# A change to a kernel

A Trainium2 kernel in raw Bass. Each change is traced through the code before it is run; then its result is given, and at the end why.

## The inputs

From the reference program:

~~~python
kernel_name = 'mk_cond_seq_d4_seqx_r8_6e42ae'
~~~

The reference program's inputs, by name, type and shape:

~~~text
x: float32 [32, 32, 256]
itok_B_1_2: int32 [32]
itok_B_17_1546: int32 [32]
_lenS: int32 [32]
L0_cond_W_down: float32 [3, 256, 128]
L0_cond_b_down: float32 [3, 128]
L0_cond_W_up: float32 [3, 128, 256]
L0_cond_b_up: float32 [3, 256]
L0_cond_gamma: float32 [3, 256]
L0_cond_beta: float32 [3, 256]
L1_cond_Wq: float32 [256, 256]
L1_cond_Wk: float32 [256, 256]
L1_cond_Wv: float32 [256, 256]
L1_cond_Wp: float32 [256, 256]
L1_cond_bp: float32 [256]
L1_cond_cW1: float32 [256, 1024]
L1_cond_cb1: float32 [1024]
L1_cond_cW2: float32 [1024, 256]
L1_cond_cb2: float32 [256]
L1_cond_mW1: float32 [512, 1024]
L1_cond_mb1: float32 [1024]
L1_cond_mW2: float32 [1024, 256]
L1_cond_mb2: float32 [256]
L2_cond_W_down: float32 [3, 256, 128]
L2_cond_b_down: float32 [3, 128]
L2_cond_W_up: float32 [3, 128, 256]
L2_cond_b_up: float32 [3, 256]
L2_cond_gamma: float32 [3, 256]
L2_cond_beta: float32 [3, 256]
L3_cond_W_down: float32 [3, 256, 128]
L3_cond_b_down: float32 [3, 128]
L3_cond_W_up: float32 [3, 128, 256]
L3_cond_b_up: float32 [3, 256]
L3_cond_ln_w: float32 [3, 256]
L3_cond_ln_b: float32 [3, 256]
~~~

## The kernel

This version passes the check below. Parts that the changes do not touch are left out, as marked.

~~~python
from contextlib import ExitStack
import concourse.bass as bass
from concourse import mybir
F32 = mybir.dt.float32
F32R = mybir.dt.float32r
I32 = mybir.dt.int32
U32 = mybir.dt.uint32
ALU = mybir.AluOpType
ACT = mybir.ActivationFunctionType
X_AXIS = mybir.AxisListType.X
P = 128
B, S, D = 32, 32, 256
N = B * S
R = 3
KD = D // P
# ... lines 16 to 19 left out
WB = P // S
WIN = N // P
MESSY = (4, 5)
FULL = WIN - len(MESSY)
PASSES = FULL + 2 * len(MESSY)
ORDER = {0: (0, 1, 2, 3, 6, 7, 4, 5), 2: tuple(range(WIN)), 3: tuple(range(WIN))}
HALF_FULL = 4
LN_EPS = 1e-5
# ... lines 28 to 38 stand in the diff
def full_column(c):
    return c if c < MESSY[0] else c - len(MESSY)
def row_column(c):
    return FULL + c - MESSY[0] if c in MESSY else full_column(c)
# ... lines 43 to 46 left out
def place_of(layer, c):
    return ORDER[layer].index(c)
def like_done(layer, c):
    return 1 + sum((d in MESSY) == (c in MESSY) for d in ORDER[layer][:place_of(layer, c)])
def passes_of(layer):
    return [(c, column) for c in ORDER[layer] for column in role_columns(c)]
def pass_of(layer, c):
    return [n for n, (d, _) in enumerate(passes_of(layer)) if d == c]
def plan():
    steps = [("order",), ("chunk_vecs",), ("fold_transpose", 0), ("fold_transpose", 1), ("vectors",), ("fold", 0, 0), ("load", 0, 0),
             ("fold", 0, 1), ("fold_low", 0)]
    first = (("up0", 1), ("center0", 2), ("down0", 0), ("load0", -1), ("turn0", 3))
    last_a = (("down2", 0), ("down3", 2), ("center2", 1), ("finish3", 4))
    last_b = (("load2", -1), ("up2", 0), ("turn2", 1), ("up3", 2))
    def tick0(t):
        for name, late in first:
            if 0 <= t - late < WIN:
                steps.append((name[:-1], 0, ORDER[0][t - late]))
    for t in range(7):
        tick0(t)
        if t == 0:
            steps.append(("rest",))
        if t == 2:
            steps.append(("seq_vecs",))
        if t in (2, 4):
            steps.append(("fold", 1, t // 4))
        if t == 5:
            steps.append(("fold_low", 1))
    steps.extend([("split", 0)])
    tick0(7)
    steps.extend([("project", 0)])
    tick0(8)
    steps.extend([("scores", 0)])
    tick0(9)
    steps.extend([("probs", 0), ("values", 0)])
    tick0(10)
# ... lines 83 to 89 stand in the diff
        steps.append(("hidden", 1, j))
        if j in (1, 4):
            steps.append(("weights", 6 + (j == 4)))
    steps.extend([("outer", 1, 0), ("weights", 8)])
    for j in range(JT):
        steps.append(("hidden", 2, j))
# ... lines 96 to 115 left out
def build(nc, a, out):
    steps = plan()
    with ExitStack() as ctx:
        at = [(nc.sbuf_base + 31) // 32 * 32]
        def place(name, shape, dt, offset=None):
            size = 4
            for n in shape[1:]:
                size *= n
            size = (size + 31) // 32 * 32
            if offset is None:
                offset = at[0]
                at[0] += size
            return nc.alloc_sbuf_tensor_at(name, shape, dt, offset=offset)
        def sem(name):
            return ctx.enter_context(nc.semaphore(name))
        bank = [ctx.enter_context(nc.psum_tensor(f"bank{b}", [P, 512], F32)) for b in range(8)]
# ... lines 132 to 135 left out
        same = place("same", [B, B], F32)
# ... lines 137 to 142 left out
        at[0] = max(at[0], scratch + 4 * KD * HALF)
# ... lines 144 to 147 left out
        part_col = place("part_col", [P, 1], F32)
# ... lines 149 to 167 left out
        over = place("over", [P, FULL], F32)
        chunk_role = place("chunk_role", [P, PASSES], F32)
# ... lines 170 to 184 left out
        rest_seat = place("rest_seat", [B, WB], F32)
        rest_values = place("rest_values", [B, 4], F32)
        from_row_i = place("from_row_i", [P, WIN], U32)
        rest_role = place("rest_role", [P, 2 * WB], F32)
        token_role_i = place("token_role_i", [P, 2], U32)
        codes = place("codes", [P, B], F32)
# ... lines 191 to 198 stand in the diff
        wdA = [place(f"wdA{i}", [P, KD, P], F32) for i in range(WSLOTS)]
        wuA = [place(f"wuA{i}", [P, D], F32) for i in range(WSLOTS)]
        wdB = [place(f"wdB{i}", [P, KD, P], F32) for i in range(WSLOTS)]
        wuB = [place(f"wuB{i}", [P, D], F32) for i in range(WSLOTS)]
# ... lines 203 to 227 left out
        cw1_at = at[0]
        cw1 = [place(f"cw1_{x}", [P, KD, HID], F32R) for x in "hl"]
        cw2_at = at[0]
        cw2 = [place(f"cw2_{x}", [P, JT, D], F32R) for x in "hl"]
        mw2 = [place(f"mw2_{x}", [P, JT, D], F32R, cw1_at + n * 4 * JT * D) for n, x in enumerate("hl")]
        ao = [[place(f"ao{h}_{x}", [P, KD, HALF], F32R) for x in "hl"] for h in range(2)]
# ... lines 234 to 241 stand in the diff
        x_tok = [place(f"x_tok{i}", [P, D], F32) for i in range(TSLOTS)]
        y_T = place("y_T", [P, KD, HALF], F32, at[0])
        wT = {w: place(f"wT_{w}", [P, KD, D], F32) for w in "qkv"}
        wqk = [place(f"wqk_{x}", [P, KD, D], F32R) for x in "hl"]
        wvp = [place(f"wvp_{x}", [P, KD, D], F32R) for x in "hl"]
# ... lines 247 to 256 left out
        at[0] = early
# ... lines 258 to 261 left out
        at[0] = max(at[0], early_end)
        ids_in = sem("ids_in")
        vectors_in = sem("vectors_in")
# ... lines 265 to 270 left out
        bu_in = sem("bu_in")
        bu_late_in = sem("bu_late_in")
# ... lines 273 to 276 left out
        constants = sem("constants")
# ... lines 278 to 286 left out
        chunk_vecs_ready = sem("chunk_vecs_ready")
# ... lines 288 to 301 left out
        role_hot_ready = sem("role_hot_ready")
        chunk_vecs_ps = sem("chunk_vecs_ps")
        seq_hot_ready = sem("seq_hot_ready")
        seq_vecs_ps = sem("seq_vecs_ps")
        seq_vecs_ready = sem("seq_vecs_ready")
# ... lines 307 to 312 left out
        xA_ready = sem("xA_ready")
# ... lines 314 to 324 left out
        normA_ready = sem("normA_ready")
# ... lines 326 to 362 left out
        def chain_bank(layer, c):
            if layer == 0:
                return 4 + place_of(0, c) % 3
            if layer == 2:
                return 4 + c % 2
            return 6 + c % 2 if c < 6 else 2 + c % 2
# ... lines 369 to 378 left out
        def half_of(phase):
            lo, width = PHASES[phase]
# ... lines 381 to 404 left out
        def _(sp):
            sp.dma_start(roles_i[:, :], a["itok_B_1_2"].partition_broadcast(P)).then_inc(ids_in, 16)
            sp.dma_start(role_col_i[:, 0:1], a["itok_B_1_2"].rearrange("(b o) -> b o", o=1)).then_inc(ids_in, 16)
            sp.dma_start(role_col_i[:, 1:2], a["itok_B_17_1546"].rearrange("(b o) -> b o", o=1)).then_inc(ids_in, 16)
# ... lines 409 to 412 left out
            def piece(p):
                slot, _ = filling(p)
                src, view, _ = pieces[p]
                if p == 1:
                    sp.wait_ge(wT_ps, 2)
                elif p == 2:
                    sp.wait_ge(fold_ps, KD)
                elif p > 2:
                    sp.wait_ge(w_ready, p - STAGE + 1)
                sp.dma_start(view(slot), src).then_inc(stage_in[slot], 16)
# ... lines 423 to 425 left out
            def adapter_weights(layer, n):
                c, column = passes_of(layer)[n]
                if layer == 3:
                    slot, down, up, done = n % WSLOTS, wdB, wuB, wB_in
                    if n >= WSLOTS:
                        sp.wait_ge(upB_ps, place_of(3, passes_of(3)[n - WSLOTS][0]) + 1)
                else:
                    i = n + (PASSES if layer else 0)
                    slot, down, up, done = i % WSLOTS, wdA, wuA, wA_in
                    if i >= WSLOTS:
                        user, m = (0, i - WSLOTS) if i - WSLOTS < PASSES else (2, i - WSLOTS - PASSES)
                        sp.wait_ge(upA_ps, lane_a(user, passes_of(user)[m][0]) + 1)
                r = role[column]
                sp.dma_start(down[slot][:, :, :],
                             a[down_w[layer]].rearrange("r (k p) n -> r p k n", p=P)[bass.ds(r, 1), :, :, :]
# ... lines 441 to 457 stand in the diff
                sp.dma_start(table[name][:, :, :], a[w].partition_broadcast(P)).then_inc(tables_in, 16)
            piece(2)
            piece(3)
            for n in range(WSLOTS):
# ... lines 462 to 469 left out
        def _(pe):
            read = [None] * 8
            def take(b, done, value):
                if read[b]:
                    pe.wait_ge(*read[b])
                read[b] = (done, value)
            def split_matmul(dst, w, x, first, last):
                pe.matmul(dst, w[0], x[0], start=first, stop=False)
                pe.matmul(dst, w[0], x[1], start=False, stop=False)
# ... lines 479 to 484 stand in the diff
            def find_order():
                pe.wait_ge(sorts_ready, 1)
                take(1, rows_in_ready, 1)
                pe.matmul(bank[1][:, 0:FULL], seat[:, :], rows_of[:, :], start=True, stop=True).then_inc(order_ps, 1)
            def rest():
                pe.wait_ge(rest_sorts_ready, 1)
                pe.wait_ge(spread_ready, 1)
                take(0, rest_ready, 1)
                pe.matmul(bank[0][:, 0:4], seat2[:, :], rest_values[:, :], start=True, stop=True)
                pe.matmul(bank[0][:, 8:8 + 2 * WB], spread[:, 0, :], sorts[:, 16:24],
# ... lines 495 to 513 stand in the diff
                pe.matmul(bank[6][:, 0:B], spread[:, 1, :], sorts[:, :], start=True, stop=True).then_inc(codes_ps, 1)
            def fold_transpose(part):
                pe.wait_ge(constants, 1)
                for n, (slot, half) in ((0, (0, 0)), (1, (0, 1))) if part == 0 else ((2, (1, 0)),):
                    pe.wait_ge(stage_in[slot], 32)
                    take(2 + n, wT_ready, n + 1)
# ... lines 520 to 524 left out
            def fold(n, m):
# ... lines 526 to 529 left out
                for t in range(KD):
                    moving = wT[right][:, t, :] if right else tiled(1)[:, KD + t, :]
                    mm = pe.matmul(bank[2 * n + 1][:, m * D:(m + 1) * D], wT[left][:, t, m * P:(m + 1) * P],
                                   moving, start=(t == 0), stop=(t == KD - 1))
                if m == KD - 1:
                    mm.then_inc(fold_ps, 1)
# ... lines 536 to 550 stand in the diff
                    x, wd, w_in, turns, done = zB[c % XSLOTS], wdB, wB_in, pass_of(3, c), downB_ps
                else:
                    i = lane_a(layer, c)
                    if layer == 2:
                        take(b, *zB_done(c))
                    pe.wait_ge(xA_ready, i + 1)
# ... lines 557 to 565 left out
                for part, n in enumerate(turns):
                    pe.wait_ge(w_in[n % WSLOTS], 32 * (n // WSLOTS + 1))
                    for k in range(KD):
                        mm = pe.matmul(bank[b][:, D + part * P:D + (part + 1) * P], wd[n % WSLOTS][:, k, :], x[:, k, :],
                                       start=False, stop=(k == KD - 1), skip_group_check=True)
                mm.then_inc(done, 1)
            def up(layer, c):
# ... lines 573 to 580 left out
                for part, n in enumerate(turns):
                    mm = pe.matmul(dst, h[:, part, :], wu[n % WSLOTS][:, :], start=False, stop=(n == turns[-1]),
                                   skip_group_check=True)
                mm.then_inc(done, 1)
            def turn(layer, c):
# ... lines 586 to 588 left out
                pe.wait_ge(normA_ready, i + 1)
# ... lines 590 to 592 left out
            def values(h):
                pe.wait_ge(fold_ready, 2)
                pe.wait_ge(x1_split, h + 1)
                for q in range(2):
                    take(2 + q, values_ready, 2 * h + q + 1)
                    for n in (2 * q, 2 * q + 1):
                        for k in range(KD):
                            mm = split_matmul(bank[2 + q][:, n % 2 * D:(n % 2 + 1) * D],
                                              [v[:, k, n * P:(n + 1) * P] for v in x1], [v[:, k, :] for v in wvp],
                                              k == 0, k == KD - 1)
                    mm.then_inc(values_ps, 1)
            def pair(base, w, x, done, read_by, h):
                for m in range(KD):
                    take(base + m, read_by, KD * h + m + 1)
                    for k in range(KD):
                        mm = split_matmul(bank[base + m][:, :], [v[:, k, m * P:(m + 1) * P] for v in w],
                                          [v[:, k, :] for v in x], k == 0, k == KD - 1)
                    mm.then_inc(done, 1)
# ... lines 611 to 614 left out
            def scores(h):
                pe.wait_ge(y_ready, KD * (h + 1))
                take(SCORE_BANKS[h], dots_copied, h + 1)
                for n in range(G):
                    for k in range(KD):
                        mm = pe.matmul(bank[SCORE_BANKS[h]][:, n * P:(n + 1) * P], y_T[:, k, n * P:(n + 1) * P],
                                       x1T[:, k, h * HALF + n * P:h * HALF + (n + 1) * P],
                                       start=(k == 0), stop=(k == KD - 1))
                mm.then_inc(scores_ps, 1)
            def mix(h):
                pe.wait_ge(values_ready, 2 * (h + 1))
                pe.wait_ge(probs_ready, h + 1)
                for m in range(KD):
                    take(m, ao_ready, KD * h + m + 1)
                    for n in range(G):
                        mm = pe.matmul(bank[m][:, n * P:(n + 1) * P], values_tok[h][:, n, m * P:(m + 1) * P],
                                       probs_T[:, n, :], start=True, stop=True)
                    mm.then_inc(mix_ps, 1)
            def hidden(phase, j):
# ... lines 634 to 644 left out
                for k, (v, kk) in enumerate(x):
                    mm = split_matmul(bank[b][:, 0:PHASES[phase][1]], [u[:, k, j * P:(j + 1) * P] for u in w],
                                      [u[:, kk, cols] for u in v], k == 0, k == len(x) - 1)
                mm.then_inc(hidden_ps, 1)
            def outer(phase, part):
# ... lines 650 to 658 left out
                for q in range(JT // 2) if phase < 3 else (part,):
                    tiles = (2 * q, 2 * q + 1)
                    pe.wait_ge(g_ready, phase * JT + tiles[-1] + 1)
                    for m in range(KD):
                        for k in tiles:
                            mm = split_matmul(bank[m][:, 0:width], [v[:, k, m * P:(m + 1) * P] for v in w],
                                              [v[:, k, 0:width] for v in g], k == 0, k == JT - 1)
                        if k == JT - 1:
                            mm.then_inc(outer_ps, 1)
            do = {"vectors": vectors, "order": find_order, "rest": rest, "chunk_vecs": chunk_vectors, "seq_vecs": seq_vectors,
# ... lines 669 to 671 left out
            for name, *args in steps:
                if name in do:
                    do[name](*args)
        @block.scalar
        def _(act):
            act.wait_ge(constants, 2)
            act.activation(gelu_first[:, :], part_col[:, :], ACT.Gelu)
            act.wait_ge(ids_in, 48)
# ... lines 680 to 689 stand in the diff
                         bank[5][:, 0:PER_ROLE * FULL]).then_inc(chunk_vecs_ready, 1)
            def seq_vectors():
                act.wait_ge(seq_vecs_ps, 1)
                act.copy(seq_vecs[:, :, :].rearrange("p v c -> p (v c)"),
                         bank[0][:, 0:PER_ROLE * 2 * WB]).then_inc(seq_vecs_ready, 1)
            def vectors():
                act.wait_ge(vectors_ps, 1)
                act.copy(vecs[:, :], bank[0][:, 0:ROWS]).then_inc(vectors_ready, 1)
            def fold_transpose(part):
                for n, w in ((0, "q"), (1, "k")) if part == 0 else ((2, "v"),):
                    act.wait_ge(wT_ps, n + 1)
                    act.copy(wT[w][:, :, :].rearrange("p t n -> p (t n)"), bank[2 + n][:, :]).then_inc(wT_ready, 1)
            def fold(n, m):
# ... lines 703 to 705 left out
                act.copy((wqk, wvp)[n][0][:, :, :].rearrange("p k n -> p (k n)"), bank[2 * n + 1][:, :]).then_inc(fold_high, 1)
            def load(layer, c):
                if layer:
                    return
                n = place_of(0, c)
                act.wait_ge(xT_ps, n + 1)
# ... lines 712 to 718 stand in the diff
                    if c >= XSLOTS:
                        act.wait_ge(upB_ps, c - XSLOTS + 1)
                    dst, done, raw = hB[c % XSLOTS], hB_ready, hB_raw
                else:
# ... lines 723 to 727 left out
                kind = (0, 2, 3).index(layer)
                if c not in MESSY:
                    act.activation(dst[:, 0, :], bank[chain_bank(layer, c)][:, D:D + P], ACT.Gelu,
                                   bias=chunk_vecs[:, BD[kind], full_column(c):full_column(c) + 1]).then_inc(done, 1)
# ... lines 732 to 737 left out
            def turn0(c):
                if c in MESSY:
                    return
                act.wait_ge(normA_T_ps, place_of(0, c) + 1)
# ... lines 742 to 764 left out
            def project(h):
                if h:
                    act.wait_ge(scores_ps, h)
                for m in range(KD):
                    act.wait_ge(project_ps, KD * h + m + 1)
                    act.copy(y_T[:, m, :], bank[PROJECT_BANKS[h] + m][:, :]).then_inc(y_ready, 1)
# ... lines 771 to 774 left out
            def mix(h):
                for m in range(KD):
                    act.wait_ge(mix_ps, KD * h + m + 1)
                    act.activation(ao[h][0][:, m, :], bank[m][:, :], ACT.Identity,
                                   bias=vecs[:, BP + m:BP + m + 1]).then_inc(ao_high, 1)
# ... lines 780 to 791 left out
            def outer(phase, part):
                if phase < 2:
                    if phase:
                        act.wait_ge(outer_ps, 2 * KD)
                    for m in range(KD):
                        act.wait_ge(cms_full_ready, KD * phase + m + 1)
                        act.copy(cms[phase][0][:, m, :], cms_full[:, m, :]).then_inc(cms_high, 1)
            do = {"vectors": vectors, "chunk_vecs": chunk_vectors, "seq_vecs": seq_vectors, "fold_transpose": fold_transpose, "fold": fold,
# ... lines 800 to 806 left out
        def _(dve):
            own = [0]
            def link(ins):
                own[0] += 1
                ins.then_inc(dve_own, 1)
                dve.wait_ge(dve_own, own[0])
            def then(ins):
                own[0] += 1
                ins.then_inc(dve_own, 1)
# ... lines 816 to 823 stand in the diff
                dve.scalar_tensor_tensor(out=role_row_of[:, :], in0=low_row[:, :], scalar=float(R),
                                         in1=tok_col[:, :], op0=ALU.mult, op1=ALU.add)
                dve.tensor_scalar(lower[:, :], count_row[0:B, :], part_col[0:B, 0:1], None, ALU.is_lt)
                dve.wait_ge(ids_in, 48)
                then(dve.tensor_scalar(roles[:, :], roles_i[:, :], 0.0, float(R - 1), ALU.max, ALU.min))
# ... lines 829 to 851 left out
                link(dve.scalar_tensor_tensor(out=is_full[:, :], in0=fours[0:B, R:R + 1], scalar=range_of[:, 0:1],
                                              in1=range_of[:, 1:2], op0=ALU.add, op1=ALU.is_lt))
                dve.tensor_scalar(rows_of[:, :], window_of[:, :], is_full[:, 0:1], row_col[0:B, 0:1],
                                  ALU.mult, ALU.mult).then_inc(sorts_ready, 1)
                link(dve.tensor_scalar(over[:, :], count_row[:, 0:FULL], bounds[:, 1:2], None, ALU.is_ge))
# ... lines 857 to 864 stand in the diff
                                  ALU.add).then_inc(rows_in_ready, 1)
                link(dve.tensor_scalar(hot_col[:, :], chunk_role[:, 0:FULL], role_row_of[:, 0:1], None, ALU.is_equal))
                dve.tensor_copy(hot[:, 0:MESSY[0], :], hot_col[:, 0:MESSY[0]].unsqueeze(2)
                                .to_broadcast([P, MESSY[0], P])).then_inc(hot_ready, 1)
            def sort_rest():
                link(dve.tensor_tensor(taken[:, :], bounds[0:B, 1:R + 1], bounds[0:B, 0:R], ALU.subtract))
                link(dve.scalar_tensor_tensor(out=left[:, :], in0=taken[:, :], scalar=-float(WB), in1=counts[0:B, 0:R],
                                              op0=ALU.mult, op1=ALU.add))
                link(dve.tensor_scalar(big[:, :], left[:, :], float(WB), None, ALU.is_ge))
                dve.tensor_tensor(left_big[:, :], left[:, :], big[:, :], ALU.mult)
                dve.tensor_scalar(offset[:, 0:1], left[:, 1:2], big[:, 0:1], None, ALU.mult)
                link(dve.tensor_scalar(left_last[:, :], left[:, 1:2], big[:, 2:3], None, ALU.mult))
                dve.tensor_scalar(offset[:, 1:2], left[:, 0:1], left_big[:, 0:1], left_big[:, 2:3], ALU.subtract, ALU.add)
                then(dve.tensor_scalar(offset[:, 2:3], left[:, 1:2], left_last[:, 0:1], left[:, 0:1],
                                       ALU.subtract, ALU.add))
                then(dve.tensor_tensor(back[:, :], range_of[:, 0:1], range_of[:, 1:2], ALU.subtract))
                then(dve.tensor_tensor(offset_pick[:, :], offset[:, :], role_of[:, :], ALU.mult))
                then(dve.scalar_tensor_tensor(out=rest_index[:, :], in0=back[:, :], scalar=float(WB),
                                              in1=counts[0:B, R:R + 1], op0=ALU.mult, op1=ALU.add))
                then(dve.tensor_reduce(offset_of[:, :], offset_pick[:, :], X_AXIS, ALU.add))
                link(dve.scalar_tensor_tensor(out=rest_place[:, :], in0=is_full[:, :], scalar=float(4 * B),
                                              in1=rest_index[:, :], op0=ALU.mult, op1=ALU.add))
                link(dve.tensor_scalar(sorts[:, 16:24], count_row[0:B, 0:2 * WB], offset_of[:, 0:1], rest_place[:, 0:1],
                                       ALU.subtract, ALU.is_equal))
                dve.tensor_reduce(rest_window[:, :], sorts[:, 16:24].rearrange("p (w j) -> p w j", j=WB), X_AXIS, ALU.add)
                link(dve.tensor_reduce(rest_seat[:, :], sorts[:, 16:24].rearrange("p (w j) -> p j w", j=WB), X_AXIS, ALU.add))
                dve.tensor_copy(seat2[:, :].rearrange("p (w s) -> p w s", s=S),
                                rest_seat[:, :].unsqueeze(2).to_broadcast([B, WB, S]))
                dve.tensor_scalar(rest_values[:, 0:2], rest_window[:, :], row_col[0:B, 0:1], None, ALU.mult)
                dve.tensor_scalar(rest_values[:, 2:4], rest_window[:, :], role_col[:, 0:1], None,
                                  ALU.mult).then_inc(rest_sorts_ready, 1)
            def rest():
                dve.wait_ge(rest_ps, 1)
                dve.tensor_scalar(from_row_i[:, FULL:WIN], bank[0][:, 0:2], tok_col[:, 0:1], None,
                                  ALU.add).then_inc(rest_rows_ready, 1)
                link(dve.tensor_scalar(rest_role[:, :], bank[0][:, 8:8 + 2 * WB], 0.0, float(R - 1), ALU.max, ALU.min))
# ... lines 901 to 908 stand in the diff
                                  ALU.not_equal).then_inc(rest_ready, 1)
                link(dve.tensor_scalar(hot_rest[:, :], rest_role[:, :], role_row_of[:, 0:1], None, ALU.is_equal))
                dve.tensor_copy(hot[:, MESSY[0]:MESSY[1] + 1, :].rearrange("p w (j s) -> p (w j) s", s=S),
                                hot_rest[:, :].unsqueeze(2).to_broadcast([P, 2 * WB, S]))
                dve.tensor_copy(hot[:, MESSY[1] + 1:WIN, :], hot_col[:, MESSY[0]:FULL].unsqueeze(2)
                                .to_broadcast([P, FULL - MESSY[0], P])).then_inc(hot_ready, 1)
            def sort_codes():
                dve.tensor_scalar(full_window[:, :], window_of[:, :], is_full[:, 0:1], None, ALU.mult)
                link(dve.tensor_scalar(full_seat[:, :], count_row[0:B, 0:WB], in_four[:, 0:1], None, ALU.is_equal))
                for lo, first, n in ((0, 0, 4), (24, 4, 2)):
                    ins = dve.tensor_tensor(sorts[:, lo:lo + WB * n].rearrange("p (w j) -> p w j", j=WB),
                                            full_window[:, first:first + n].unsqueeze(2).to_broadcast([B, n, WB]),
                                            full_seat[:, :].unsqueeze(1).to_broadcast([B, n, WB]), ALU.mult)
                ins.then_inc(code_sorts_ready, 1)
            def targets():
# ... lines 924 to 930 left out
            def first_bias():
                dve.wait_ge(bu_in, 16)
                dve.tensor_copy(bu_high[:, 0, :], bu_rows[:, 0, :]).then_inc(bu_high_ready, 1)
                dve.wait_ge(bu_high_ready, 1)
                dve.scalar_tensor_tensor(out=bu[:, 0, :], in0=bu_high[:, 0, :].bitcast(F32), scalar=low_row[:, 0:1],
                                         in1=bu_rows[:, 0, :], op0=ALU.mult, op1=ALU.add).then_inc(bu_ready, 1)
            def fold(n):
                dve.wait_ge(fold_high, n + 1)
                w = (wqk, wvp)[n]
                dve.tensor_tensor(w[1][:, :, :].rearrange("p k n -> p (k n)"), bank[2 * n + 1][:, :],
                                  w[0][:, :, :].rearrange("p k n -> p (k n)").bitcast(F32),
                                  ALU.subtract).then_inc(fold_ready, 1)
            def late_biases():
                dve.wait_ge(bu_late_in, 2 * 16)
                dve.tensor_copy(bu_high[:, 1:R, :], bu_rows[:, 1:R, :]).then_inc(bu_high_ready, 1)
                dve.wait_ge(bu_high_ready, 2)
                dve.scalar_tensor_tensor(out=bu[:, 1:R, :], in0=bu_high[:, 1:R, :].bitcast(F32),
                                         scalar=low_row[:, 0:1], in1=bu_rows[:, 1:R, :],
                                         op0=ALU.mult, op1=ALU.add).then_inc(bu_late_ready, 1)
# ... lines 950 to 960 left out
            def moments(y, st, mv, var, k, done):
                link(dve.bn_stats(st[:, k, :], y))
                link(dve.bn_aggr(mv[:, k, :], st[:, k, :]))
                dve.tensor_scalar(var[:, k, 0:1], mv[:, k, 1:2], LN_EPS, None, ALU.add).then_inc(done, 1)
            role = {}
            def load(layer, c):
# ... lines 967 to 971 left out
                dve.tensor_scalar(xA[i % XSLOTS][:, :, :], x1T[:, :, c * P:(c + 1) * P], 0.0, 1.0,
                                  ALU.max, ALU.min).then_inc(xA_ready, 1)
            def down(layer, c):
# ... lines 975 to 983 left out
                dve.tensor_tensor(h, h, keep[:, c - MESSY[0], :, :].rearrange("p k j -> p (k j)").unsqueeze(2)
                                  .to_broadcast([P, 2 * WB, S]), ALU.mult).then_inc(done, 1)
            def turn(layer, c):
# ... lines 987 to 989 left out
                if layer == 0:
                    if c == MESSY[0]:
                        dve.wait_ge(seq_vecs_ready, 1)
# ... lines 993 to 1012 left out
            def center(layer, c):
# ... lines 1014 to 1018 left out
                dve.tensor_scalar(yA[k][:, :], bank[chain_bank(layer, c)][:, 0:D], mvA[:, k, 0:1], rstdA[:, k, 1:2],
                                  ALU.subtract, ALU.mult).then_inc(normA_ready, 1)
            def finish(layer, c):
# ... lines 1022 to 1035 left out
                dve.scalar_tensor_tensor(out=yB[k][:, :], in0=bank[chain_bank(3, c)][:, 0:D], scalar=mvB[:, k, 0:1],
                                         in1=gamma, op0=ALU.subtract, op1=ALU.mult).then_inc(normB_ready, 1)
                dve.wait_ge(normB_ready, c + 1)
                dve.scalar_tensor_tensor(out=yB[k][:, :], in0=yB[k][:, :], scalar=rstdB[:, k, 1:2],
                                         in1=beta, op0=ALU.mult, op1=ALU.add).then_inc(out_ready, 1)
            def split(h):
                dve.wait_ge(x1_window, KD * (HALF_FULL if h == 0 else FULL))
# ... lines 1043 to 1049 left out
                dve.tensor_tensor(x1[1][:, :, :], src, x1[0][:, :, :].bitcast(F32), ALU.subtract).then_inc(x1_split, 1)
            def scores(h):
                dve.wait_ge(scores_ps, h + 1)
                for q in range(WB):
                    lo, hi = S * q, S * (q + 1)
# ... lines 1055 to 1059 left out
                dve.tensor_tensor(dots[:, :, :], dots[:, :, :], peak[:, :].unsqueeze(2).to_broadcast([P, G, S]),
                                  ALU.subtract).then_inc(dots_ready, 1)
            def soften(h):
# ... lines 1063 to 1069 left out
                else:
                    dve.wait_ge(constants, 3)
                for q in range(WB):
                    lo, hi = S * q, S * (q + 1)
                    ins = dve.transpose(probs_T[lo:hi, :, lo:hi], probs[lo:hi, :, :])
                ins.then_inc(probs_ready, 1)
            def mix(h):
                for m in range(KD):
                    dve.wait_ge(ao_high, KD * h + m + 1)
                    dve.scalar_tensor_tensor(out=ao[h][1][:, m, :], in0=bank[m][:, :],
                                             scalar=vecs[:, BP + m:BP + m + 1], in1=ao[h][0][:, m, :].bitcast(F32),
                                             op0=ALU.add, op1=ALU.subtract).then_inc(ao_ready, 1)
            def hidden(phase, j):
                n, width = phase * JT + j, PHASES[phase][1]
                dve.wait_ge(g_high, n + 1)
                dve.tensor_tensor(g[1][:, j, 0:width], g_full[n % 2][:, 0:width], g[0][:, j, 0:width].bitcast(F32),
                                  ALU.subtract).then_inc(g_ready, 1)
                if n < FULL:
                    role[n] = dve.value_load(chunk_role_i[0:1, n:n + 1], min_val=0, max_val=R - 1)
            def outer(phase, part):
# ... lines 1090 to 1092 left out
                if phase < 2:
                    if phase:
                        dve.wait_ge(sum_ready, KD)
                    for m in range(KD):
                        dve.wait_ge(outer_ps, KD * phase + m + 1)
                        dve.tensor_tensor(cms_full[:, m, :].rearrange("p (b s) -> p b s", s=S),
                                          bank[m][:, :].rearrange("p (b s) -> p b s", s=S),
                                          target[:, m, h * (B // 2):(h + 1) * (B // 2)].unsqueeze(2).to_broadcast([P, B // 2, S]),
                                          ALU.add).then_inc(cms_full_ready, 1)
                    for m in range(KD):
                        dve.wait_ge(cms_high, KD * phase + m + 1)
                        dve.tensor_tensor(cms[h][1][:, m, :], cms_full[:, m, :], cms[h][0][:, m, :].bitcast(F32),
                                          ALU.subtract).then_inc(cms_ready, 1)
                else:
                    lo, width = PHASES[phase]
                    dve.wait_ge(sum_ready, KD * (lo // HALF + 1))
                    for m in range(KD):
                        dve.wait_ge(outer_ps, KD * phase + m + 1)
                        part = x1T[:, m, lo:lo + width]
                        dve.scalar_tensor_tensor(out=part, in0=bank[m][:, 0:width],
# ... lines 1113 to 1120 stand in the diff
            for name, *args in steps:
                if name in do:
                    do[name](*args)
        @block.gpsimd
        def _(pool):
            own = [0]
            def link(ins):
                own[0] += 1
                ins.then_inc(pool_own, 1)
                pool.wait_ge(pool_own, own[0])
            link(pool.memset(ident[:, :], 0.0))
            link(pool.memset(bu_rows[:, :, :], 0.0))
            pool.affine_select(out=ident[:, :], in_=ident[:, :], compare_op=ALU.not_equal, fill=1.0, base=0,
                               pattern=[[-1, P]], channel_multiplier=1).then_inc(constants, 1)
            def iota(dst, pattern, base=0, mult=0):
                return pool.iota(dst, pattern, base=base, channel_multiplier=mult,
                                 allow_small_or_imprecise_dtypes=True)
            iota(count_row[:, :], [[1, B]])
# ... lines 1139 to 1144 stand in the diff
            pool.memset(bounds[:, R:R + 1], float(FULL))
            iota(part_col2[:, :], [[0, 1]], P, 1)
            pool.memset(power[:, :], -0.5).then_inc(constants, 1)
            for row, w, n in ((BP, "L1_cond_bp", KD), (CB1, "L1_cond_cb1", JT), (CB2, "L1_cond_cb2", KD),
                              (MB1, "L1_cond_mb1", JT), (MB2, "L1_cond_mb2", KD)):
                pool.dma_start(vec_rows[row:row + n, :], a[w].rearrange("(n p) -> n p", p=P)).then_inc(mlp_vectors_in, 16)
            def weights(p):
# ... lines 1152 to 1154 left out
                pool.tensor_tensor(parts[1], view(slot), parts[0].bitcast(F32), ALU.subtract).then_inc(w_ready, 1)
# ... lines 1156 to 1161 left out
            def find_order():
                pool.wait_ge(rows_in_ready, 1)
                for c in ORDER[0][0:FULL]:
                    gather(c)
                    if c == 3:
                        pool.memset(probs_T[:, :, :], 0.0).then_inc(constants, 1)
            def rest():
# ... lines 1169 to 1171 left out
            def fold_low(n):
# ... lines 1173 to 1198 left out
            def outer(phase, part):
                if phase < 2:
                    for m in range(KD):
                        pool.wait_ge(cms_full_ready, KD * phase + m + 1)
                        half = x1T[:, m, phase * HALF:(phase + 1) * HALF]
                        pool.tensor_tensor(half, half, cms_full[:, m, :], ALU.add).then_inc(sum_ready, 1)
            do = {"order": find_order, "rest": rest, "fold_low": fold_low, "weights": weights, "up": up, "finish": finish, "outer": outer}
# ... lines 1206 to 1225 left out
~~~

## The check

Each version is built for the chip and then run in the instruction-level simulator with its race detector on. The run must end, and the outputs must be finite and agree with the reference within bounds. A version can fail by a data race, a semaphore race, a deadlock, NaN or inf, wrong values, a read of memory that it has not written, or a refusal by the build. The simulator fills memory that was never written with NaN and refuses most reads of bytes that still belong to an earlier tile.

## Change 1, to the kernel above

~~~diff
--- before.py
+++ after.py
@@ -28,11 +28,12 @@
 SCALE = float(D) ** -0.5
 BD, GAMMA0, BETA0, GAMMA2, BETA2 = (0, 1, 2), 3, 5, 7, 9
 PER_ROLE = 11
-BP = 0
+BP = PER_ROLE * R
 CB1, CB2 = BP + KD, BP + KD + JT
 MB1, MB2 = CB2 + KD, CB2 + KD + JT
 ROWS = MB2 + KD
 XSLOTS, YSLOTS, WSLOTS, TSLOTS = 3, 4, 4, 8
+LOAD_BANKS = (2, 2, 1, 2, 1, 2, 1, 2)
 PROJECT_BANKS, SCORE_BANKS = (0, 4), (2, 7)
 PHASES = ((0, HALF), (HALF, HALF), (0, HALF), (HALF, HALF // 2), (HALF + HALF // 2, HALF // 2))
 STAGE = 3
@@ -83,7 +84,7 @@
     steps.extend([("split", 1), ("mix", 0), ("project", 1), ("weights", 0), ("values", 1), ("weights", 1),
                   ("scores", 1), ("probs", 1), ("weights", 2), ("weights", 3)])
     steps.extend([("hidden", 0, j) for j in range(4)])
-    steps.extend([("mix", 1), ("codes",)])
+    steps.extend([("codes",), ("mix", 1)])
     steps.extend([("hidden", 0, j) for j in range(4, 8)])
     steps.extend([("weights", 4), ("outer", 0, 0), ("weights", 5)])
     for j in range(JT):
@@ -191,8 +192,15 @@
         keep = place("keep", [P, 2, 2, WB], F32)
         vecs = place("vecs", [P, ROWS], F32)
         chunk_vecs = place("chunk_vecs", [P, PER_ROLE, FULL], F32)
-        role_hot = place("role_hot", [R, FULL], F32)
-        seq_hot = place("seq_hot", [R, 2 * WB], F32)
+        third_row = place("third_row", [P, PER_ROLE + 1], F32)
+        past_third = place("past_third", [P, PER_ROLE + 1], F32)
+        third_mask = place("third_mask", [P, PER_ROLE], F32)
+        third_of = place("third_of", [P, 1], F32)
+        row_role = place("row_role", [P, 1], F32)
+        role_hot = place("role_hot", [PER_ROLE * R, FULL], F32)
+        role_pick = place("role_pick", [PER_ROLE * R, PER_ROLE, FULL], F32)
+        seq_hot = place("seq_hot", [PER_ROLE * R, 2 * WB], F32)
+        seq_pick = place("seq_pick", [PER_ROLE * R, PER_ROLE, 2 * WB], F32)
         seq_vecs = place("seq_vecs", [P, PER_ROLE, 2 * WB], F32)
         target = place("target", [P, KD, B], F32)
         stage = [place(f"stage{i}", [P, HID], F32) for i in range(STAGE)]
@@ -234,8 +242,7 @@
         bu_at = at[0] - 2 * 4 * KD * HALF
         bu_rows = place("bu_rows", [P, R, D], F32, bu_at)
         bu_high = place("bu_high", [P, R, D], F32R, bu_at + 4 * R * D)
-        role_rows = place("role_rows", [R, PER_ROLE, P], F32, at[0])
-        vec_rows = place("vec_rows", [ROWS, P], F32, at[0] + 4 * PER_ROLE * P)
+        vec_rows = place("vec_rows", [ROWS, P], F32, at[0])
         g = [place(f"g_{x}", [P, JT, HALF], F32R) for x in "hl"]
         g_full = [place(f"g_full{i}", [P, HALF], F32) for i in range(2)]
         early = at[0]
@@ -441,17 +448,16 @@
                              .rearrange("r p k n -> (r p) k n")).then_inc(done[slot], 16)
                 sp.dma_start(up[slot][:, :],
                              a[up_w[layer]][bass.ds(r, 1), :, :].rearrange("r p n -> (r p) n")).then_inc(done[slot], 16)
+            sp.wait_ge(constants, 1)
+            for m, w in enumerate(("L0_cond_b_up", "L2_cond_b_up", "L3_cond_b_up")):
+                sp.dma_start(bu_rows[0:2 * R, m, :],
+                             a[w].unsqueeze(0).to_broadcast([2, R, D])).then_inc(bu_late_in if m else bu_in, 16)
             sp.wait_ge(chunks_ready, 1)
             for n in range(PASSES):
                 if n == FULL:
                     sp.wait_ge(rest_roles_ready, 1)
                 load_role(passes_of(0)[n][1])
                 adapter_weights(0, n)
-                if n == 0:
-                    sp.wait_ge(constants, 1)
-                    for m, w in enumerate(("L0_cond_b_up", "L2_cond_b_up", "L3_cond_b_up")):
-                        sp.dma_start(bu_rows[0:2 * R, m, :],
-                                     a[w].unsqueeze(0).to_broadcast([2, R, D])).then_inc(bu_late_in if m else bu_in, 16)
                 if n in (4, 7):
                     piece((4, 7).index(n))
             for name, w in (("gamma3", "L3_cond_ln_w"), ("beta3", "L3_cond_ln_b")):
@@ -479,6 +485,7 @@
                 return pe.matmul(dst, w[1], x[0], start=False, stop=last)
             def vectors():
                 pe.wait_ge(constants, 1)
+                pe.wait_ge(vectors_in, (3 + 4 * KD) * 16)
                 pe.wait_ge(mlp_vectors_in, 5 * 16)
                 take(0, vectors_ready, 1)
                 pe.transpose(bank[0][:, 0:ROWS], vec_rows[:, :], ident[0:ROWS, 0:ROWS]).then_inc(vectors_ps, 1)
@@ -495,19 +502,15 @@
                           start=True, stop=True).then_inc(rest_ps, 1)
             def chunk_vectors():
                 pe.wait_ge(role_hot_ready, 1)
-                pe.wait_ge(vectors_in, 7 * 16)
+                pe.wait_ge(vectors_in, (3 + 4 * KD) * 16)
                 take(5, chunk_vecs_ready, 1)
-                for v in range(PER_ROLE):
-                    mm = pe.matmul(bank[5][:, v * FULL:(v + 1) * FULL], role_rows[:, v, :], role_hot[:, :],
-                                   start=True, stop=True)
-                mm.then_inc(chunk_vecs_ps, 1)
+                pe.matmul(bank[5][:, 0:PER_ROLE * FULL], vec_rows[0:PER_ROLE * R, :],
+                          role_pick[:, :, :].rearrange("p v c -> p (v c)"), start=True, stop=True).then_inc(chunk_vecs_ps, 1)
             def seq_vectors():
                 pe.wait_ge(seq_hot_ready, 1)
                 take(0, seq_vecs_ready, 1)
-                for v in range(PER_ROLE):
-                    mm = pe.matmul(bank[0][:, v * 2 * WB:(v + 1) * 2 * WB], role_rows[:, v, :], seq_hot[:, :],
-                                   start=True, stop=True)
-                mm.then_inc(seq_vecs_ps, 1)
+                pe.matmul(bank[0][:, 0:PER_ROLE * 2 * WB], vec_rows[0:PER_ROLE * R, :],
+                          seq_pick[:, :, :].rearrange("p v c -> p (v c)"), start=True, stop=True).then_inc(seq_vecs_ps, 1)
             def codes_sorted():
                 pe.wait_ge(code_sorts_ready, 1)
                 take(6, codes_ready, 1)
@@ -536,15 +539,17 @@
             def load(layer, c):
                 if layer:
                     return
-                b = chain_bank(0, c)
+                b = LOAD_BANKS[place_of(0, c)]
                 n = place_of(0, c)
-                take(b, normA_ready, n + 1)
+                take(b, xA_ready, n + 1)
                 pe.wait_ge(x_in[n], 16)
                 for m in range(KD):
                     tr = pe.transpose(bank[b][:, m * P:(m + 1) * P], x_tok[n][:, m * P:(m + 1) * P], ident[:, :])
                 tr.then_inc(xT_ps, 1)
             def down(layer, c):
                 b = chain_bank(layer, c)
+                if layer == 0:
+                    take(b, normA_ready, place_of(0, c) + 1)
                 if layer == 3:
                     take(b, normB_ready, c + 1)
                     pe.wait_ge(*zB_done(c))
@@ -680,10 +685,12 @@
             act.copy(spread[:, 0, :], role_col_i[:, 0:1].to_broadcast([B, P]))
             act.copy(spread[:, 1, :], role_col_i[:, 1:2].to_broadcast([B, P])).then_inc(spread_ready, 1)
             for kind, w in enumerate(("L0_cond_b_down", "L2_cond_b_down", "L3_cond_b_down")):
-                act.dma_start(role_rows[:, kind, :], a[w]).then_inc(vectors_in, 16)
+                act.dma_start(vec_rows[R * kind:R * (kind + 1), :], a[w]).then_inc(vectors_in, 16)
             for v, w in ((GAMMA0, "L0_cond_gamma"), (BETA0, "L0_cond_beta"), (GAMMA2, "L2_cond_gamma"),
                          (BETA2, "L2_cond_beta")):
-                act.dma_start(role_rows[:, v:v + KD, :].rearrange("r m f -> r (m f)"), a[w]).then_inc(vectors_in, 16)
+                for m in range(KD):
+                    act.dma_start(vec_rows[R * (v + m):R * (v + m + 1), :],
+                                  a[w][:, m * P:(m + 1) * P]).then_inc(vectors_in, 16)
             def chunk_vectors():
                 act.wait_ge(chunk_vecs_ps, 1)
                 act.copy(chunk_vecs[:, :, :].rearrange("p v c -> p (v c)"),
@@ -712,7 +719,7 @@
                 if n >= XSLOTS:
                     act.wait_ge(downA_ps, n - XSLOTS + 1)
                 act.copy(xA[n % XSLOTS][:, :, :].rearrange("p k n -> p (k n)"),
-                         bank[chain_bank(0, c)][:, 0:D]).then_inc(xA_ready, 1)
+                         bank[LOAD_BANKS[n]][:, 0:D]).then_inc(xA_ready, 1)
             def down(layer, c):
                 if layer == 3:
                     act.wait_ge(downB_ps, c + 1)
@@ -816,8 +823,14 @@
                 dve.wait_ge(dve_own, own[0] - 1)
             def find_windows():
                 dve.wait_ge(constants, 2)
+                dve.tensor_scalar(past_third[:, :], third_row[:, :], part_col[:, 0:1], None, ALU.is_le)
                 link(dve.tensor_scalar(past[:, :], seq_from[:, :], part_col[:, 0:1], None, ALU.is_le))
+                then(dve.tensor_tensor(third_mask[:, :], past_third[:, 0:PER_ROLE], past_third[:, 1:PER_ROLE + 1],
+                                       ALU.subtract))
+                then(dve.tensor_reduce(third_of[:, :], past_third[:, 1:PER_ROLE + 1], X_AXIS, ALU.add))
                 link(dve.tensor_reduce(seq_col[:, :], past[:, :], X_AXIS, ALU.add))
+                dve.scalar_tensor_tensor(out=row_role[:, :], in0=third_of[:, :], scalar=-float(R), in1=part_col[:, :],
+                                         op0=ALU.mult, op1=ALU.add)
                 link(dve.scalar_tensor_tensor(out=tok_col[:, :], in0=seq_col[:, :], scalar=-float(S),
                                               in1=part_col[:, :], op0=ALU.mult, op1=ALU.add))
                 link(dve.tensor_scalar(low_row[:, :], tok_col[:, :], float(R), -1.0, ALU.is_ge, ALU.mult))
@@ -857,8 +870,12 @@
                 link(dve.scalar_tensor_tensor(out=chunk_role[:, 0:FULL], in0=count_row[:, 0:FULL], scalar=bounds[:, 2:3],
                                               in1=over[:, :], op0=ALU.is_ge, op1=ALU.add))
                 dve.tensor_copy(chunk_role_i[:, 0:FULL], chunk_role[:, 0:FULL]).then_inc(chunks_ready, 1)
-                dve.tensor_scalar(role_hot[:, :], chunk_role[0:R, 0:FULL], part_col[0:R, 0:1], None,
-                                  ALU.is_equal).then_inc(role_hot_ready, 1)
+                link(dve.tensor_scalar(role_hot[:, :], chunk_role[0:PER_ROLE * R, 0:FULL], row_role[0:PER_ROLE * R, 0:1],
+                                       None, ALU.is_equal))
+                dve.tensor_tensor(role_pick[:, :, :],
+                                  role_hot[:, :].unsqueeze(1).to_broadcast([PER_ROLE * R, PER_ROLE, FULL]),
+                                  third_mask[0:PER_ROLE * R, :].unsqueeze(2).to_broadcast([PER_ROLE * R, PER_ROLE, FULL]),
+                                  ALU.mult).then_inc(role_hot_ready, 1)
             def find_order():
                 dve.wait_ge(order_ps, 1)
                 dve.tensor_scalar(from_row_i[:, 0:FULL], bank[1][:, 0:FULL], tok_col[:, 0:1], None,
@@ -901,8 +918,12 @@
                 by_window = rest_role[:, :].rearrange("p (w j) -> p w j", j=WB)
                 dve.tensor_copy(chunk_role_i[:, FULL:PASSES].rearrange("p (w j) -> p w j", j=2),
                                 by_window[:, :, 0:WB:WB - 1]).then_inc(rest_roles_ready, 1)
-                dve.tensor_scalar(seq_hot[:, :], rest_role[0:R, :], part_col[0:R, 0:1], None,
-                                  ALU.is_equal).then_inc(seq_hot_ready, 1)
+                link(dve.tensor_scalar(seq_hot[:, :], rest_role[0:PER_ROLE * R, :], row_role[0:PER_ROLE * R, 0:1], None,
+                                       ALU.is_equal))
+                dve.tensor_tensor(seq_pick[:, :, :],
+                                  seq_hot[:, :].unsqueeze(1).to_broadcast([PER_ROLE * R, PER_ROLE, 2 * WB]),
+                                  third_mask[0:PER_ROLE * R, :].unsqueeze(2).to_broadcast([PER_ROLE * R, PER_ROLE, 2 * WB]),
+                                  ALU.mult).then_inc(seq_hot_ready, 1)
                 dve.tensor_copy(token_role_i[:, :], bank[0][:, 2:4]).then_inc(token_roles_ready, 1)
                 dve.tensor_tensor(keep[:, :, 0, :], by_window, by_window[:, :, 0:1].to_broadcast([P, 2, WB]), ALU.is_equal)
                 dve.tensor_tensor(keep[:, :, 1, :], by_window, by_window[:, :, 0:1].to_broadcast([P, 2, WB]),
@@ -1113,8 +1134,8 @@
                                                  scalar=vecs[:, MB2 + m:MB2 + m + 1], in1=part,
                                                  op0=ALU.add, op1=ALU.add).then_inc(x2_ready, 1)
             find_windows()
-            do = {"order": lambda: (find_order(), first_bias(), sort_rest()), "fold_low": fold, "rest": rest,
-                  "seq_vecs": sort_codes, "codes": targets,
+            do = {"order": lambda: (find_order(), sort_rest(), first_bias(), sort_codes()), "fold_low": fold, "rest": rest,
+                   "codes": targets,
                   "weights": weights, "load": load, "down": down, "turn": turn, "up": up, "center": center, "finish": finish,
                   "split": split, "scores": scores, "probs": soften, "mix": mix,
                   "hidden": hidden, "outer": outer}
@@ -1139,6 +1160,7 @@
             iota(part_col[:, :], [[0, 1]], 0, 1)
             iota(seq_from[:, :], [[S, WB - 1]], S, 0)
             iota(four_row[:, :], [[WB, 8]], WB - 1, 0)
+            iota(third_row[:, :], [[R, PER_ROLE + 1]])
             iota(row_col[:, :], [[0, 1]], 0, S)
             pool.memset(counts[:, :], 0.0)
             link(pool.memset(bounds[:, :], 0.0))
~~~

### Trace

1. Hunks in diff order.
 - Constants: `BP` goes from 0 to `PER_ROLE * R` = 33. With KD=2 and JT=8, CB1=35, CB2=43, MB1=45, MB2=53, ROWS=55 (was 22). `LOAD_BANKS` is new.
 - `plan`: `codes` moves before `mix 1`.
 - Tiles: `third_row`, `past_third`, `third_mask`, `third_of`, `row_role`, `role_pick`, `seq_pick` are new; the hots grow to 33 partitions; `role_rows` goes; `vec_rows` moves to `at[0]`.
 - SP: the `bu_rows` loads move ahead of `chunks_ready`.
 - PE: `vectors` and `chunk_vectors` wait for 11*16 on `vectors_in`; 11 matmuls become one, in bank 5 and in bank 0; layer 0 loads use banks 2 and 1; `down` takes the chain bank.
 - ACT: DMAs go into `vec_rows`; the x copy reads `LOAD_BANKS[n]`.
 - DVE: masks, picks, and the places of `sort_rest`, `first_bias`, `sort_codes`.
 - Pool: `iota(third_row...)`.

2. Who fills `vec_rows`? ACT writes rows 0:3, 3:6 and 6:9 for the three down biases. The gamma and beta DMAs use v+m = 3..10, hence rows 9..32 in threes. That is 3+8 = 11 DMAs, 176 on `vectors_in`, equal to `(3 + 4 * KD) * 16`. Each wait is for the whole total, so no partial count is used. Pool writes 33:35, 35:43, 43:45, 45:53, 53:55 and adds 80. The transpose of `vec_rows[:, :]` reads 55 rows and waits for both totals. `chunk_vectors` reads only 0:33, so Pool's rows may still be in flight. No row stays NaN, and no written rows overlap a concurrent read.

3. Does `vec_rows` collide with `g` at the same offset? The tile is 512 bytes per partition, inside the `g` area that `hidden` first fills. Its readers are `chunk_vecs`, `vectors` and `seq_vecs`, all far earlier on PE. Hidden 0 needs later PE matmuls before any `g` write, and PE matmuls complete in program order as the Trainium skill's page on TensorE states. Closed.

4. Mask arithmetic. `third_row` = 0,3,...,33. For p=0, `past_third` = 1,0,...; the mask is 1 at v=0, `third_of`=0, `row_role`=0. For p=16, entries 0..5 are 1; the mask is 1 at v=5, `third_of`=5, role 1. For p=32, entries 0..10 are 1; the mask is 1 at v=10, `third_of`=10, role 2. Row R*v+r thus pairs with v and r. The output column is v*FULL+c, 66 columns, and ACT reads `p v c -> p (v c)` with the same order. The sequence form gives 88 columns. Both fit one bank. Products are 0/1 times finite rows.

5. Are the DVE reads ordered? `past_third` has no increment, but the next `link(past)` raises own to 1 and waits 1, on a FIFO engine, so the earlier one has finished. `then(third_mask)` is own=2 and waits 1; `then(third_of)` is own=3 and waits 2; both read only `past_third`. `link(seq_col)` is own=4 and waits 4, so `third_of` has landed before `row_role`. `link(tok_col)` waits 5, covering `row_role`. Later `then` calls are relative to own, so the shift is harmless. `link(role_hot)` precedes `role_pick`, and `link(seq_hot)` precedes `seq_pick`. All operands start at partition 0, so no two inputs lie in different quadrants. `chunk_role[0:33]` is valid because `over` and `chunk_role` are computed on all partitions; `rest_role` likewise.

6. Is `third_row` ready? Its iota stands before `link(pool.memset(bounds...))` and before `power`, whose increment makes `constants` 2. `find_windows` begins with `dve.wait_ge(constants, 2)`. The skill warns that Pool cores run apart, but an instruction's increment needs all eight, and each core handles its instructions in order. Closed.

7. The `bu_rows` loads: `sp.wait_ge(constants, 1)` travels with them. The memset is linked before the `affine_select` that increments `constants`. `first_bias` still waits `bu_in` 16 and `late_biases` waits 32. Loading earlier removes no reader's wait, and SP waits here only for Pool, so no cycle forms.

8. DVE order. Does `sort_codes` need `rest`? It reads `window_of`, `is_full`, `in_four` and `count_row`, of which the printed lines use the first two in `find_windows`; `in_four` comes from left-out lines. It writes `sorts` columns 0:16 and 24:32, while PE `rest` reads 16:24, so the overlap in time touches disjoint bytes. The codes matmul reads all 32 columns after `code_sorts_ready`, and `sort_rest` is before it on DVE. The removed `seq_vecs` entry held only `sort_codes`.

9. Load banks. Place 0 takes bank 2 behind (`wT_ready`,1). Place 1 takes bank 2 behind `xA_ready` 1; place 2 takes bank 1 behind the fold's reader, whose take is left out; place 3, bank 2, waits `xA_ready` 2; place 4, bank 1, waits 3; place 5 waits 4; place 6 waits 5; place 7 waits 6. ACT's copy is the only reader and increments in place order, so value n+1 is right. The copy uses `LOAD_BANKS[n]` with the same n.

10. Can these waits lock? Place 5 is issued at t=4 and needs copy n=3, which waits `downA_ps` 1 from PE's `down` at t=0. Place 7 at t=6 needs copy n=5, which waits `downA_ps` 3 from t=2. For place 2, `fold_low` 0 stands before tick 0; DVE's `fold` waits `fold_high`, coming from PE folds already issued. No cycle. Then `project 0` takes bank 1 behind `xA_ready` 7 and `scores 0` takes bank 2 behind 8; both are reached by the t=6 copies.

11. Chain banks. `down` place 3 uses bank 4 and waits `normA_ready` 1, given by center place 0 at t=2; place 7, bank 5, waits for place 4's value 5, center at t=6. Place 0 waits `wT_ready` 3 and place 1 waits `chunk_vecs_ready`. In layer 0, all reads of a chain bank's 0:D end with center.

12. Written-bits: `down` writes at D onward with `start=False`. Does it rely on the transpose that has left this bank? Layers 2 and 3 never had that transpose and use the same function, and in layer 0 the transposed x in 0:D had to be overwritten, not added to. That points to a starting matmul in the left-out lines 557-565, which cannot be confirmed in print.

13. `codes` before `mix 1`: PE and DVE follow the same list. DVE has finished hidden 0..3 before `targets`, and the codes matmul needs only `code_sorts_ready` and bank 6's reader. Mix banks are 0 and 1. No new cycle appears.

14. Space grows by 128 bytes for `vecs` and about 0.9 KiB for the other tiles; the total cannot be formed.

15. Weighing: every traced count, bank and mask agrees. The riskiest new access is layer 0's `down` in a bank without its transpose; `take(b, normA_ready, place_of(0, c) + 1)` orders it, and the bits rest on the left-out starting matmul. The forecast is a pass.

Verdict before the run: it passes the check (chance of passing: 86 in 100).

### Result

The version passed the check.

## Why change 1 passed

A near version failed with a data race:

~~~text
RaceCondition: Single-core race (core 0)
WRITE(role_rows_183) without proper synchronization with prior op WRITE(role_rows_183) that updates vectors_in to 32, but this WRITE only waited on vectors_in >= 0. Both are SDMA packets (numbered per (queue, engine) ring, over the whole run, in the order their producers registered them): prior is packets on HWDGE queue of Activation (qActDynamicHW) engines 0,1,2 (#1 on engine 0); current is packets on HWDGE queue of Activation (qActDynamicHW) engines 0,1,2 (#3 on engine 0): same ring (engine 0), but no packet from #1 up to (not including) #3 carries DMB or WB, and a bit on the later packet it [cut]
[cut]
~~~

From that version to this one (the hunks that bear on the fault; 12 others are left out):

~~~diff
--- before.py
+++ after.py
@@ -27,8 +27,7 @@
 LN_EPS = 1e-5
 SCALE = float(D) ** -0.5
-BD, GAMMA0, BETA0, GAMMA2, BETA2 = (0, 5, 6), 1, 3, 7, 9
-FIRST = 5
+BD, GAMMA0, BETA0, GAMMA2, BETA2 = (0, 1, 2), 3, 5, 7, 9
 PER_ROLE = 11
-BP = 0
+BP = PER_ROLE * R
 CB1, CB2 = BP + KD, BP + KD + JT
 MB1, MB2 = CB2 + KD, CB2 + KD + JT
@@ -687,18 +686,18 @@
             act.copy(spread[:, 1, :], role_col_i[:, 1:2].to_broadcast([B, P])).then_inc(spread_ready, 1)
             for kind, w in enumerate(("L0_cond_b_down", "L2_cond_b_down", "L3_cond_b_down")):
-                act.dma_start(role_rows[:, kind, :], a[w]).then_inc(vectors_in, 16)
+                act.dma_start(vec_rows[R * kind:R * (kind + 1), :], a[w]).then_inc(vectors_in, 16)
             for v, w in ((GAMMA0, "L0_cond_gamma"), (BETA0, "L0_cond_beta"), (GAMMA2, "L2_cond_gamma"),
                          (BETA2, "L2_cond_beta")):
-                act.dma_start(role_rows[:, v:v + KD, :].rearrange("r m f -> r (m f)"), a[w]).then_inc(vectors_in, 16)
-            def chunk_vectors(part):
-                b, lo, hi = ((5, 0, FIRST), (6, FIRST, PER_ROLE))[part]
-                act.wait_ge(chunk_vecs_ps, part + 1)
-                act.copy(chunk_vecs[:, lo:hi, :].rearrange("p v c -> p (v c)"),
-                         bank[b][:, lo * FULL:hi * FULL]).then_inc(chunk_vecs_ready, 1)
-            def seq_vectors(part):
-                b, lo, hi = ((0, 0, FIRST), (6, FIRST, PER_ROLE))[part]
-                act.wait_ge(seq_vecs_ps, part + 1)
-                act.copy(seq_vecs[:, lo:hi, :].rearrange("p v c -> p (v c)"),
-                         bank[b][:, P + lo * 2 * WB:P + hi * 2 * WB]).then_inc(seq_vecs_ready, 1)
+                for m in range(KD):
+                    act.dma_start(vec_rows[R * (v + m):R * (v + m + 1), :],
+                                  a[w][:, m * P:(m + 1) * P]).then_inc(vectors_in, 16)
+            def chunk_vectors():
+                act.wait_ge(chunk_vecs_ps, 1)
+                act.copy(chunk_vecs[:, :, :].rearrange("p v c -> p (v c)"),
+                         bank[5][:, 0:PER_ROLE * FULL]).then_inc(chunk_vecs_ready, 1)
+            def seq_vectors():
+                act.wait_ge(seq_vecs_ps, 1)
+                act.copy(seq_vecs[:, :, :].rearrange("p v c -> p (v c)"),
+                         bank[0][:, 0:PER_ROLE * 2 * WB]).then_inc(seq_vecs_ready, 1)
             def vectors():
                 act.wait_ge(vectors_ps, 1)
~~~

The easiest place to break is the set of eleven ACT DMAs filling `vec_rows` with no wait between them. `vec_rows[R * kind:R * (kind + 1), :]` takes rows 0:3, 3:6 and 6:9. `BD, GAMMA0, BETA0, GAMMA2, BETA2 = (0, 1, 2), 3, 5, 7, 9` starts the gamma and beta writes at row 9, and they end at row 32. No row has two writers, so completion order among the DMAs does not matter, and `vectors` and `chunk_vectors` wait for the whole `(3 + 4 * KD) * 16`; `seq_vectors`, the third reader, has no such wait of its own and comes after them on PE.

The near version set `BD, GAMMA0` to (0, 5, 6) and 1 but still wrote biases with `role_rows[:, kind, :]`, kinds 0, 1, 2. The message's prior write takes `vectors_in` to 32, which is the second DMA of the list, kind 1. The only later DMA that covers index 1 again is the fourth, `GAMMA0`, on `v:v + KD` = 1:3, and #3 against #1 agrees with that place. The message gives the rule: same ring, no barrier bit between, and a wait only on `vectors_in` >= 0. The skill page on DMA agrees that two DMAs on one queue are not ordered in their writes. The kernel before change 1 also issued its `role_rows` DMAs without waits; the same 0, 1, 2 and 3, 5, 7, 9 kept them disjoint. The new mask and pick reads are held by `link` and `then`. Chip behaviour: not run.

The trace in hindsight. The forecast was right. Step 2 decided the point that the near run exposes: it listed rows 0:3, 3:6, 6:9 and 9..32 and the total of 176. It named overlap only against reads, though its rows also exclude two writers. 

Step 12 guessed a starting matmul in left-out lines. Step 9's `take` for bank 1 and step 8's `in_four` also rested on left-out lines, and step 14 formed no space total. The pass settles these doubts for the check: the build found space, and values and ordering held in the simulator. It settles nothing about the chip.

To carry over. When constants that index a packed parameter tile are renumbered, or its DMA destinations are moved, list the range each DMA writes and check that no two unwaited DMAs share one, because sharing a queue does not order their writes.
